# Attention stage: next-batch layer-norm moved to a hand-written step table, with per-step work reordered on the tensor, scalar and vector engines

A Trainium2 kernel in raw Bass, reviewed for correctness before it was run.

## The reference

~~~python
import numpy as np
import jax
import jax.numpy as jnp
def _softmax(x, axis=-1):
    return jax.nn.softmax(x, axis=axis)
def _gelu(x):
    return jax.nn.gelu(x, approximate=True)
def _silu(x):
    return jax.nn.silu(x)
def _sigmoid(x):
    return jax.nn.sigmoid(x)
def _layernorm(x, axis=-1, eps=1e-05):
    m = jnp.mean(x, axis=axis, keepdims=True)
    v = jnp.var(x, axis=axis, keepdims=True)
    return (x - m) / jnp.sqrt(v + eps)
def _scatter_add(tgt, idx, src, axis=0):
    return tgt.at[idx].add(src)
def _segment_sum(src, seg, n):
    return jax.ops.segment_sum(src, seg, n)
kernel_name = 'mk_adaln_d1_jaxref_r2_9c056e'
def setup_inputs(seed: int=0):
    np.random.seed(seed)
    _w = jnp.asarray
    def _L0_attn_setup():
        import jax, jax.numpy as jnp
        import numpy as np
        B, T, DM = (2, 1024, 512)
        DH = 128
        NH = DM // DH
        ROTARY_BASE = 10000.0
        def fractional_rope(x, base):
            dh = x.shape[-1]
            rot, skip = jnp.split(x, 2, axis=-1)
            width = rot.shape[-1]
            half = width // 2
            t = rot.shape[-2]
            positions = jnp.arange(t)[:, None]
            dims = jnp.arange(half)
            ang_freqs = jnp.power(base, -dims / half)[None, :]
            radians = positions * ang_freqs
            cos = jnp.cos(radians).astype(x.dtype)
            sin = jnp.sin(radians).astype(x.dtype)
            even, odd = jnp.split(rot, 2, axis=-1)
            r_even = even * cos - odd * sin
            r_odd = even * sin + odd * cos
            return jnp.concatenate([r_even, r_odd, skip], axis=-1)
        key = jax.random.key(seed)
        ks = jax.random.split(key, 5)
        scale = (1.0 / DM) ** 0.5
        x = jax.random.normal(ks[0], (B, T, DM), dtype=jnp.float32)
        wq = jax.random.normal(ks[1], (NH, DM, DH), dtype=jnp.float32) * scale
        wk = jax.random.normal(ks[2], (NH, DM, DH), dtype=jnp.float32) * scale
        wv = jax.random.normal(ks[3], (NH, DM, DH), dtype=jnp.float32) * scale
        wo = jax.random.normal(ks[4], (NH * DH, DM), dtype=jnp.float32) * (1.0 / (NH * DH)) ** 0.5
        return {'x': x, 'wq': wq, 'wk': wk, 'wv': wv, 'wo': wo}
    _L0_attn_in = _L0_attn_setup()
    def _L0_ffn_setup():
        import jax, jax.numpy as jnp
        import numpy as np
        HIDDEN = 512
        INTER = 2048
        key = jax.random.key(seed)
        k1, k2, k3, k4, k5 = jax.random.split(key, 5)
        hidden_states = jax.random.normal(k1, (4, 1024, HIDDEN), dtype=jnp.float32)
        W1 = jax.random.normal(k2, (HIDDEN, INTER), dtype=jnp.float32) * (1.0 / np.sqrt(HIDDEN))
        b1 = jax.random.normal(k3, (INTER,), dtype=jnp.float32) * 0.02
        W2 = jax.random.normal(k4, (INTER, HIDDEN), dtype=jnp.float32) * (1.0 / np.sqrt(INTER))
        b2 = jax.random.normal(k5, (HIDDEN,), dtype=jnp.float32) * 0.02
        return {'hidden_states': hidden_states, 'W1': W1, 'b1': b1, 'W2': W2, 'b2': b2}
    _L0_ffn_in = _L0_ffn_setup()
    _L0_c = _w((lambda *s: np.random.randn(*s).astype(np.float32) * 0.05)(8, 512))
    _L0_wmod = _w((lambda *s: np.random.randn(*s).astype(np.float32) * 0.05)(512, 6 * 512) * 512 ** (-0.5))
    _d = {'L0_attn_x': _L0_attn_in['x'], 'L0_attn_wq': _L0_attn_in['wq'], 'L0_attn_wk': _L0_attn_in['wk'], 'L0_attn_wv': _L0_attn_in['wv'], 'L0_attn_wo': _L0_attn_in['wo'], 'L0_ffn_W1': _L0_ffn_in['W1'], 'L0_ffn_b1': _L0_ffn_in['b1'], 'L0_ffn_W2': _L0_ffn_in['W2'], 'L0_ffn_b2': _L0_ffn_in['b2'], 'L0_c': _L0_c, 'L0_wmod': _L0_wmod}
    _x0 = _d['L0_attn_x']
    _d['L0_attn_x'] = jax.random.normal(jax.random.fold_in(jax.random.key(seed), 1), (8, 1024, 512), dtype=_x0.dtype)
    del _x0
    return _d
def reference(L0_attn_x, L0_attn_wq, L0_attn_wk, L0_attn_wv, L0_attn_wo, L0_ffn_W1, L0_ffn_b1, L0_ffn_W2, L0_ffn_b2, L0_c, L0_wmod):
    def _L0_attn_ref(x, wq, wk, wv, wo):
        import jax, jax.numpy as jnp
        import numpy as np
        B, T, DM = (2, 1024, 512)
        DH = 128
        NH = DM // DH
        ROTARY_BASE = 10000.0
        def fractional_rope(x, base):
            dh = x.shape[-1]
            rot, skip = jnp.split(x, 2, axis=-1)
            width = rot.shape[-1]
            half = width // 2
            t = rot.shape[-2]
            positions = jnp.arange(t)[:, None]
            dims = jnp.arange(half)
            ang_freqs = jnp.power(base, -dims / half)[None, :]
            radians = positions * ang_freqs
            cos = jnp.cos(radians).astype(x.dtype)
            sin = jnp.sin(radians).astype(x.dtype)
            even, odd = jnp.split(rot, 2, axis=-1)
            r_even = even * cos - odd * sin
            r_odd = even * sin + odd * cos
            return jnp.concatenate([r_even, r_odd, skip], axis=-1)
        b, t, dm = x.shape
        q = jnp.einsum('btd,hdk->bhtk', x, wq)
        k = jnp.einsum('btd,hdk->bhtk', x, wk)
        v = jnp.einsum('btd,hdk->bhtk', x, wv)
        q = fractional_rope(q, ROTARY_BASE)
        k = fractional_rope(k, ROTARY_BASE)
        inv_sqrt_dh = DH ** (-0.5)
        q = q * inv_sqrt_dh
        k = k * inv_sqrt_dh
        s = jnp.einsum('bhik,bhjk->bhij', q, k)
        i = jnp.arange(t)[:, None]
        j = jnp.arange(t)[None, :]
        mask = jnp.less(i, j).astype(s.dtype)
        s = s - 1e+30 * mask
        p = jax.nn.softmax(s, axis=-1)
        o = jnp.einsum('bhij,bhjv->bihv', p, v)
        o = jnp.reshape(o, (b, t, NH * DH))
        return jnp.einsum('bto,od->btd', o, wo)
    def _L0_ffn_ref(hidden_states, W1, b1, W2, b2):
        import jax, jax.numpy as jnp
        import numpy as np
        HIDDEN = 512
        INTER = 2048
        h = jax.nn.relu(jnp.einsum('bsh,hi->bsi', hidden_states, W1) + b1)
        return jnp.einsum('bsi,ih->bsh', h, W2) + b2
    x = L0_attn_x
    mod = (_silu(L0_c) @ L0_wmod).reshape(L0_c.shape[0], 6, 1, -1)
    sa, ca, ga, sb, cb, gb = (mod[:, 0], mod[:, 1], mod[:, 2], mod[:, 3], mod[:, 4], mod[:, 5])
    ga = (2 * (ga >= 0) - 1) * jnp.maximum(jnp.abs(ga), 0.25)
    gb = (2 * (gb >= 0) - 1) * jnp.maximum(jnp.abs(gb), 0.25)
    h = _layernorm(x, axis=-1) * (1 + ca) + sa
    x = x + ga * _L0_attn_ref(h, L0_attn_wq, L0_attn_wk, L0_attn_wv, L0_attn_wo)
    h = _layernorm(x, axis=-1) * (1 + cb) + sb
    x = x + gb * _L0_ffn_ref(h, L0_ffn_W1, L0_ffn_b1, L0_ffn_W2, L0_ffn_b2)
    return x
_drawn_inputs = setup_inputs
def setup_inputs(seed=0):
    import zlib
    import numpy as np
    out = dict(_drawn_inputs(seed))
    spreads = {}
    factors = {'L0_attn_wq': 8.0, 'L0_attn_wk': 8.0, 'L0_ffn_b1': 8.0, 'L0_ffn_b2': 8.0}
    for name, (base, spread) in spreads.items():
        noise = np.random.default_rng([zlib.crc32(name.encode()), seed]).standard_normal(out[name].shape)
        drawn = base * np.exp(spread * noise) if base else spread * noise
        out[name] = jnp.asarray(drawn.astype(out[name].dtype))
    for name, factor in factors.items():
        out[name] = (out[name] * factor).astype(out[name].dtype)
    return out
~~~

## The kernel before

This version passed the check below.

Parts that the change does not touch are left out, as marked.

~~~python
from contextlib import ExitStack
import numpy as np
import concourse.bass as bass
from concourse import mybir
F32 = mybir.dt.float32
F32R = mybir.dt.float32r
BF16 = mybir.dt.bfloat16
ALU = mybir.AluOpType
ACT = mybir.ActivationFunctionType
AX = mybir.AxisListType
P = 128
B, T, D = 8, 1024, 512
H, DH = 4, 128
INTER = 2048
KB = D // P
NT = T // P
IB = INTER // P
ROT = DH // 2
HALF = ROT // 2
QKV = 3 * DH
EPS = 1e-5
GATE_MIN = 0.25
MASKED = -1e30
STEPS = H * NT
CHUNKS = NT + NT // 2
GT = 4
GROUPS = NT // GT
SA, CA, GA, SB, CB, GB, B2G = range(7)
WO_STEP = [1, 2, 4, 5, 7, 8, 10, 11]
LN_STEP = (H - 2) * NT
LN_EVERY = 2
TAIL_STEPS = 14
def p_column(i):
    return P * (i * (i + 1) // 2)
def chunks_of(i):
    return [2 * i, 2 * i + 1] if i < NT // 2 else [NT // 2 + i]
class Step:
    def __init__(self, b, k, kind):
        self.b, self.k, self.kind = b, k, kind
        self.h, self.i = divmod(k, NT)
        self.n = b * STEPS + k
        self.scores = kind != "tail"
        self.project = self.has_project(k)
        self.natural = (kind not in ("first", "tail")) if k == 0 else self.has_project(k - 1)
        self.turn = kind != "tail" if k < 2 else self.has_project(k - 2)
        self.out = [j for j, s in enumerate(WO_STEP) if s == k] if kind != "first" else []
    def has_project(self, k):
        return self.kind in ("first", "middle") or (self.kind == "last" and k < STEPS - NT)
    def has_chunk(self, s):
        if s < NT:
            return not (self.kind == "first" and self.h == 0 or self.kind == "tail" and self.h > 0)
        return self.kind != "tail"
    def chunk_count(self, s):
        return self.b * (H * CHUNKS) + self.h * CHUNKS + s + 1 - NT
    def chunk(self, s):
        if s < 0:
            return 0, GT - 1, (self.h + 1) % 2
        if s < NT:
            return 1, s, (self.h + 1) % 2
        return 0, s - NT, self.h % 2
    def ln(self, step):
        t, rest = divmod(self.k - LN_STEP - step, LN_EVERY)
        return t if self.kind in ("first", "middle") and rest == 0 and 0 <= t < NT else None
def batch_rows(engine, body):
    body(0, "first", STEPS)
    with engine.Fori(1, B - 1) as b:
        body(b, "middle", STEPS)
    body(B - 1, "last", STEPS)
    body(B, "tail", TAIL_STEPS)
def wait_alone(engine, semaphore, value, passed, at_least):
    value = value if isinstance(value, int) else engine.to_reg(value)
    engine.wait_ge(passed, at_least)
    engine.wait_ge(semaphore, value)
def prepare(nc, t, mod_table, w):
    with ExitStack() as ctx:
        def sb(name, shape, dt=F32):
            return ctx.enter_context(nc.sbuf_tensor(name, shape, dt))
        def sem(name):
            return ctx.enter_context(nc.semaphore(name))
        stage = sb("weight_stage", [P, 2, 4, H, DH])
        wmod = sb("wmod_stage", [P, KB, 6 * D])
        mask = sb("mask", [P, P])
        c_cols = sb("c_cols", [P, KB, B])
        e_cols = sb("e_cols", [P, KB, B])
        d_cols = sb("d_cols", [P, KB, B])
        r_cols = sb("r_cols", [P, KB, B])
        silu = sb("silu", [P, KB, B])
        rows = sb("mod_rows", [B, 7, D])
        b2_rows = sb("b2_rows", [B, D])
        mag = sb("gate_magnitude", [B, 2, D])
        sign = sb("gate_sign", [B, 2, D])
        acc = [ctx.enter_context(nc.psum_tensor(f"mod_acc{r}", [P, D], F32)) for r in range(6)]
        c_in = sem("c_loaded")
        const_in = sem("tables_loaded")
        wmod_in = [sem(f"wmod{k}_loaded") for k in range(KB)]
        stage_in = [sem(f"stage{j}_loaded") for j in range(2)]
        split = sem("weights_split")
        exp_done = sem("exp_done")
        chain = sem("vector_chain")
        silu_done = sem("silu_done")
        acc_done = sem("mod_rows_multiplied")
        rows_done = sem("mod_rows_done")
        stored = sem("mod_rows_stored")
# ... lines 104 to 121 left out
        def _(act):
            for j in range(4):
                if j >= 2:
                    act.wait_ge(split, 2 * (j - 1))
                for kb in range(KB):
                    if j < 3:
                        src = sources[j][:, kb * P:(kb + 1) * P, :].rearrange("h p k -> p h k")
                        act.dma_start(stage[:, j % 2, kb, :, :], src).then_inc(stage_in[j % 2], 16)
                    else:
                        act.dma_start(stage[:, 1, kb, :, :].rearrange("p h k -> p (h k)"),
                                      t["wo"][kb * P:(kb + 1) * P, :]).then_inc(stage_in[1], 16)
# ... lines 133 to 136 left out
        def _(dve):
# ... lines 138 to 142 left out
            def weights(j):
                dve.wait_ge(stage_in[j % 2], 16 * KB * (j // 2 + 1))
                for kb in range(KB):
                    src = stage[:, j % 2, kb, :, :]
                    if j < 3:
                        hi = w["wqkv_hi"][:, kb, :, j * DH:(j + 1) * DH]
                        lo = w["wqkv_lo"][:, kb, :, j * DH:(j + 1) * DH]
                    else:
                        hi = w["wo_hi"][:, kb, :].rearrange("p (h k) -> p h k", h=H)
                        lo = w["wo_lo"][:, kb, :].rearrange("p (h k) -> p h k", h=H)
                    f = 1.0 / DH if j == 0 else 1.0
                    if f == 1.0:
                        link(dve.tensor_copy(hi, src))
                    else:
                        link(dve.tensor_scalar(hi, src, f, None, ALU.mult))
                    ins = dve.scalar_tensor_tensor(out=lo, in0=src, scalar=f, in1=hi.bitcast(F32),
                                                   op0=ALU.mult, op1=ALU.subtract)
# ... lines 160 to 163 left out
            dve.wait_ge(exp_done, 1)
            link(dve.tensor_scalar(d_cols[:], e_cols[:], 1.0, None, ALU.add))
            link(dve.reciprocal(r_cols[:], d_cols[:]))
            dve.tensor_tensor(silu[:], c_cols[:], r_cols[:], ALU.mult).then_inc(silu_done, 1)
# ... lines 168 to 172 left out
            for r in (CA, CB):
                dve.tensor_scalar(rows[:, r, :], acc[r][0:B, :], 1.0, None, ALU.add)
            for j, r in enumerate((GA, GB)):
                dve.tensor_scalar(mag[:, j, :], acc[r][0:B, :], -1.0, None, ALU.mult)
                link(dve.tensor_scalar(sign[:, j, :], acc[r][0:B, :], 0.0, 2.0, ALU.is_ge, ALU.mult))
                link(dve.tensor_tensor(mag[:, j, :], acc[r][0:B, :], mag[:, j, :], ALU.max))
                link(dve.tensor_scalar(mag[:, j, :], mag[:, j, :], GATE_MIN, None, ALU.max))
                link(dve.scalar_tensor_tensor(out=rows[:, r, :], in0=sign[:, j, :], scalar=-1.0,
                                              in1=mag[:, j, :], op0=ALU.add, op1=ALU.mult))
# ... lines 182 to 191 left out
def attention(nc, t, mod_table, x1, w):
    x_tiles = t["x"].rearrange("b (i p) d -> b i p d", p=P)
    x1_tiles = x1.rearrange("b (i p) d -> b i p d", p=P)
    with ExitStack() as ctx:
        def sb(name, shape, dt=F32):
            return ctx.enter_context(nc.sbuf_tensor(name, shape, dt))
        def psum(name, shape):
            return ctx.enter_context(nc.psum_tensor(name, shape, F32))
        def sem(name):
            return ctx.enter_context(nc.semaphore(name))
        def pair(name, shape):
            return sb(name + "_hi", shape, F32R), sb(name + "_lo", shape, F32R)
        wqkv_hi, wqkv_lo, wo_hi, wo_lo = w["wqkv_hi"], w["wqkv_lo"], w["wo_hi"], w["wo_lo"]
        ident = w["ident"]
# ... lines 206 to 277 left out
        def _(sp):
# ... lines 279 to 301 left out
            def body(b, kind, steps):
                for k in range(steps):
                    st = Step(b, k, kind)
                    if k == 1 and kind in ("first", "middle"):
                        load_ln_rows(b + 1)
                    for j in [j for j, s in enumerate(WO_STEP) if kind != "first" and s + 1 == k]:
                        store(b - 1, j)
                        if j + 2 < NT:
                            load_res(b - 1, j + 2)
                    if k == WO_STEP[-1] + 2 and kind != "tail":
                        load_ga(b)
                        load_res(b, 0)
                        load_res(b, 1)
                    t_ln = st.ln(-3)
                    if t_ln is not None:
                        load_ln(b + 1, t_ln)
            batch_rows(sp, body)
            for j in range(2):
                sp.wait_ge(x1_out[j], 16 * B * NT // 2)
        @block.tensor
        def _(pe):
            def three(out, a_hi, a_lo, b_hi, b_lo, start, stop):
                pe.matmul(out, a_hi, b_hi, start=start, stop=False)
                pe.matmul(out, a_hi, b_lo, start=False, stop=False)
                return pe.matmul(out, a_lo, b_hi, start=False, stop=stop)
            def project(b, h, i, kbs):
                if kbs[0] == 0:
# ... lines 329 to 335 left out
                if kbs[-1] == KB - 1:
                    ins.then_inc(qkv_done, 1)
            def turn(n, i):
                pe.wait_ge(rotated, n + 1)
                if not (isinstance(n, int) and n == 0):
# ... lines 341 to 343 left out
            def scores(st):
                i, par = st.i, st.h % 2
                pe.wait_ge(qk_lo_done, st.n + 1)
                if not (st.kind == "first" and st.k == 0):
                    pe.wait_ge(exp_done, st.n)
                q_cols = slice(i * P, (i + 1) * P)
# ... lines 350 to 358 left out
            def slot(st, s):
                if s < CHUNKS and st.has_chunk(s):
                    group, j, _ = st.chunk(s)
                    done = (st.b * H + st.h - (1 if group == 1 else 0)) * GROUPS + group + 1
                    pe.wait_ge(probs_done, done * (GT - 1))
                    pe.wait_ge(last_probs_done, done)
                    count = st.chunk_count(s)
                    if not (st.kind == "first" and st.h == 0 and s < NT + 2):
                        pe.wait_ge(pT_lo_done, count - 2)
                    for i in range(max(j, GT * group), GT * group + GT):
# ... lines 369 to 372 left out
                if st.has_chunk(s - 1):
                    group, j, par = st.chunk(s - 1)
                    pe.wait_ge(pT_lo_done, st.chunk_count(s - 1))
                    if j == 0 and not (st.kind == "first" and st.h == 0):
                        before = st.b * (2 * H) + 2 * st.h + (0 if group == 0 else -1)
                        pe.wait_ge(oT_done, before)
                    c0 = max(0, j - GT * group) * P
                    buf = (s - 1) % 2
                    three(o_ps[:, c0:], v_hi[:, par, j, :], v_lo[:, par, j, :],
                          pT_hi[:, buf, c0:], pT_lo[:, buf, c0:], j == 0,
                          j == GT * group + GT - 1).then_inc(pv_done, 1)
            def turn_ln(b, i):
                pe.wait_ge(normed, b * NT + i + 1)
                if not (isinstance(b, int) and b == 0 and i == 0):
                    pe.wait_ge(hT_lo_done, b * NT + i)
                if i == 0 and not (isinstance(b, int) and b <= 1):
                    pe.wait_ge(gated_done, (b - 1) * NT)
                for kb in range(KB):
                    ins = pe.transpose(mix_ps[:, kb * P:(kb + 1) * P], x_ln[:, i % 2, kb * P:(kb + 1) * P], ident[:])
                ins.then_inc(ln_turned, 1)
            def output(b, i):
                pe.wait_ge(oT_lo_done, b * NT + i + 1)
                if i == 0:
                    if not (isinstance(b, int) and b == B - 1):
                        pe.wait_ge(hT_lo_done, (b + 2) * NT)
                else:
                    pe.wait_ge(gated_done, b * NT + i)
                for h in range(H):
                    ins = three(mix_ps[:], oT_tile_hi[:, h, :], oT_tile_lo[:, h, :],
                                wo_hi[:, h, :], wo_lo[:, h, :], h == 0, h == H - 1)
                ins.then_inc(y_done, 1)
            for i in range(NT):
                turn_ln(0, i)
                if i > 0:
                    project(0, 0, i - 1, range(KB))
                if i > 1:
                    turn(i - 2, i - 2)
            project(0, 0, NT - 1, range(KB))
            def body(b, kind, steps):
                for k in range(steps):
                    st = Step(b, k, kind)
                    i = st.i
                    nb, nh = (b + 1, 0) if st.h == H - 1 else (b, st.h + 1)
                    if kind == "tail" and k >= NT:
                        for j in st.out:
                            output(b - 1, j)
                        continue
                    if st.scores:
                        scores(st)
                    todo = chunks_of(i)
                    slot(st, todo[0])
                    if st.project:
                        project(nb, nh, i, range(0, KB // 2))
                    if st.turn:
                        turn(st.n + NT - 2, (i - 2) % NT)
                    if len(todo) > 1:
                        slot(st, todo[1])
                    if st.project:
                        project(nb, nh, i, range(KB // 2, KB))
                    for j in st.out:
                        output(b - 1, j)
                    t_ln = st.ln(0)
                    if t_ln is not None:
                        turn_ln(b + 1, t_ln)
            batch_rows(pe, body)
        @block.scalar
        def _(act):
            def natural(n, i):
                act.wait_ge(qkv_done, n + 1)
                if not (isinstance(n, int) and n < 2):
                    act.wait_ge(turned, n - 1)
                    act.wait_ge(v_lo_done, n - 1)
                act.activation(nat[:, i % 2, :], qkv_ps[:, 0:QKV], ACT.Copy).then_inc(nat_copied, 1)
            def v_high(n, i, par):
                act.wait_ge(nat_copied, n + 1)
                act.activation(v_hi[:, par, i, :], nat[:, i % 2, 2 * DH:QKV], ACT.Copy).then_inc(v_hi_done, 1)
            def oT_tile_hi_of(b, i):
                act.wait_ge(oT_done, b * (2 * H) + 2 * H - 1 + i // GT)
                if not (isinstance(b, int) and b == 0 and i == 0):
                    act.wait_ge(y_done, b * NT + i)
                act.activation(oT_tile_hi[:], oT[:, :, i * P:(i + 1) * P], ACT.Copy).then_inc(oT_hi_done, 1)
            def qk_hi(n, i, par):
                act.wait_ge(turned, n + 1)
                cols = slice(i * P, (i + 1) * P)
                act.activation(qT_hi[:, cols], turn_ps[:, 0:P], ACT.Copy)
                act.activation(kT_hi[:, par, cols], turn_ps[:, P:2 * P], ACT.Copy).then_inc(qk_hi_done, 1)
            def hT_hi_of(b, i):
                act.wait_ge(ln_turned, b * NT + i + 1)
                act.activation(hT_hi[:, :, i * P:(i + 1) * P], mix_ps[:].rearrange("p (k c) -> p k c", k=KB),
                               ACT.Copy).then_inc(hT_hi_done, 1)
            def pT_hi_of(st, s):
                if s < CHUNKS and st.has_chunk(s):
                    group, j, _ = st.chunk(s)
                    c0 = max(0, j - GT * group) * P
                    act.wait_ge(pT_done, st.chunk_count(s))
                    act.activation(pT_hi[:, s % 2, c0:], pT_ps[s % 2][:, c0:], ACT.Copy).then_inc(pT_hi_done, 1)
            def attended(st, s):
                if st.has_chunk(s - 1):
                    group, _, _ = st.chunk(s - 1)
                    act.wait_ge(pv_done, st.chunk_count(s - 1))
                    head = (st.h - 1) % H
                    if head == 0 and not (st.kind == "first"):
                        act.wait_ge(oT_lo_done, (st.b - 1) * NT + (group + 1) * GT)
                    act.activation(oT[:, head, group * GT * P:(group + 1) * GT * P], o_ps[:],
                                   ACT.Copy).then_inc(oT_done, 1)
            def exps(st):
                i = st.i
                W = (i + 1) * P
                act.wait_ge(max_done, st.n + 1)
                act.activation(probs[:, p_column(i):p_column(i) + W], s_ps[:, 0:W], ACT.Exp,
                               bias=neg_max[:, i:i + 1], accum_out=row_sum[:, i:i + 1]).then_inc(exp_done, 1)
            for i in range(NT):
                hT_hi_of(0, i)
                if i > 0:
                    natural(i - 1, i - 1)
                    v_high(i - 1, i - 1, 0)
                if i > 1:
                    qk_hi(i - 2, i - 2, 0)
            natural(NT - 1, NT - 1)
            v_high(NT - 1, NT - 1, 0)
            def body(b, kind, steps):
                for k in range(steps):
                    st = Step(b, k, kind)
                    i = st.i
                    todo = chunks_of(i)
                    if st.natural:
                        natural(st.n + NT - 1, (i - 1) % NT)
                    if kind == "tail" and k > NT // 2:
                        for j in st.out:
                            oT_tile_hi_of(b - 1, j)
                        continue
                    for j in st.out:
                        oT_tile_hi_of(b - 1, j)
                    if len(todo) > 1:
                        pT_hi_of(st, todo[0])
                    if i == 0:
                        attended(st, 0)
                    if st.natural:
                        v_high(st.n + NT - 1, (i - 1) % NT, (st.h + (i > 0)) % 2)
                    if st.scores:
                        exps(st)
                    if st.turn:
                        qk_hi(st.n + NT - 2, (i - 2) % NT, (st.h + (i > 1)) % 2)
                    pT_hi_of(st, todo[-1])
                    if i == NT // 2:
                        attended(st, NT)
                    t_ln = st.ln(0)
                    if t_ln is not None:
                        hT_hi_of(b + 1, t_ln)
            batch_rows(act, body)
        @block.vector
        def _(dve):
            def ropes(n, i):
                dve.wait_ge(nat_copied, n + 1)
                if not (isinstance(n, int) and n == 0):
                    dve.wait_ge(rotated, n)
                qk = nat[:, i % 2, 0:2 * DH].rearrange("p (t c) -> p t c", t=2)
                even, odd = slice(0, HALF), slice(HALF, ROT)
                def table(name, part):
                    return w[name][:, i:i + 1, part].to_broadcast([P, 2, part.stop - part.start])
                dve.tensor_tensor(by_cos[:], qk[:, :, 0:ROT], table("cos", slice(0, ROT)), ALU.mult)
                dve.tensor_tensor(by_sin[:, :, even], qk[:, :, odd], table("sin", even), ALU.mult)
                dve.tensor_tensor(by_sin[:, :, odd], qk[:, :, even], table("sin", odd), ALU.mult).then_inc(ropes_done, 1)
            def rotate(n, i):
                dve.wait_ge(ropes_done, n + 1)
                qk = nat[:, i % 2, 0:2 * DH].rearrange("p (t c) -> p t c", t=2)
                dve.tensor_tensor(qk[:, :, 0:ROT], by_cos[:], by_sin[:], ALU.add).then_inc(rotated, 1)
            def v_low(n, i, par):
                dve.wait_ge(v_hi_done, n + 1)
                dve.tensor_tensor(v_lo[:, par, i, :], nat[:, i % 2, 2 * DH:QKV], v_hi[:, par, i, :].bitcast(F32),
                                  ALU.subtract).then_inc(v_lo_done, 1)
            def qk_lo(n, i, par):
                dve.wait_ge(qk_hi_done, n + 1)
                cols = slice(i * P, (i + 1) * P)
                dve.tensor_tensor(qT_lo[:, cols], turn_ps[:, 0:P], qT_hi[:, cols].bitcast(F32), ALU.subtract)
                dve.tensor_tensor(kT_lo[:, par, cols], turn_ps[:, P:2 * P], kT_hi[:, par, cols].bitcast(F32),
                                  ALU.subtract).then_inc(qk_lo_done, 1)
            def hT_lo_of(b, i):
                dve.wait_ge(hT_hi_done, b * NT + i + 1)
                dve.tensor_tensor(hT_lo[:, :, i * P:(i + 1) * P], mix_ps[:].rearrange("p (k c) -> p k c", k=KB),
                                  hT_hi[:, :, i * P:(i + 1) * P].bitcast(F32), ALU.subtract).then_inc(hT_lo_done, 1)
            def pT_lo_of(st, s):
                if s < CHUNKS and st.has_chunk(s):
                    group, j, _ = st.chunk(s)
                    c0 = max(0, j - GT * group) * P
                    dve.wait_ge(pT_hi_done, st.chunk_count(s))
                    dve.tensor_tensor(pT_lo[:, s % 2, c0:], pT_ps[s % 2][:, c0:], pT_hi[:, s % 2, c0:].bitcast(F32),
                                      ALU.subtract).then_inc(pT_lo_done, 1)
            def maxima(st):
# ... lines 562 to 568 left out
            def normalise(st):
                i = st.i
                dve.wait_ge(inv_done, st.n + 1)
                p = probs[:, p_column(i):p_column(i + 1)]
                dve.tensor_scalar(p, p, inv_sum[:, i:i + 1], None, ALU.mult).then_inc(last_probs_done, 1)
            def ln_stats(b, i):
                dve.wait_ge(x_ln_in[i % 2], b * (NT // 2 * 16) + (i // 2 + 1) * 16)
# ... lines 576 to 585 left out
                dve.wait_ge(scaled, b * NT + i + 1)
                dve.wait_ge(rstd_done, b * NT + i + 1)
                dve.scalar_tensor_tensor(out=x, in0=x, scalar=rstd[:, i % 2, :], in1=row_sa[:],
                                         op0=ALU.mult, op1=ALU.add).then_inc(normed, 1)
            def oT_tile_lo_of(b, i):
                dve.wait_ge(oT_hi_done, b * NT + i + 1)
                dve.tensor_tensor(oT_tile_lo[:], oT[:, :, i * P:(i + 1) * P], oT_tile_hi[:].bitcast(F32),
                                  ALU.subtract).then_inc(oT_lo_done, 1)
            def gate(b, i):
                dve.wait_ge(y_done, b * NT + i + 1)
                if i == 0:
                    dve.wait_ge(ga_in, b * 16 + 16)
                if not (isinstance(b, int) and b == 0 and i == 0):
                    dve.wait_ge(x1_done, b * NT + i)
                dve.tensor_tensor(gated[:], mix_ps[:], row_ga[:], ALU.mult).then_inc(gated_done, 1)
            ln_stats(0, 0)
            for i in range(NT):
                ln_apply(0, i)
                if i + 1 < NT:
                    ln_stats(0, i + 1)
                hT_lo_of(0, i)
                if i > 0:
                    ropes(i - 1, i - 1)
                    v_low(i - 1, i - 1, 0)
                    rotate(i - 1, i - 1)
                if i > 1:
                    qk_lo(i - 2, i - 2, 0)
            ropes(NT - 1, NT - 1)
            v_low(NT - 1, NT - 1, 0)
            rotate(NT - 1, NT - 1)
            def body(b, kind, steps):
                for k in range(steps):
                    st = Step(b, k, kind)
                    i = st.i
                    todo = chunks_of(i)
                    if kind != "first":
                        for j in [j for j, s in enumerate(WO_STEP) if s + 1 == k]:
                            gate(b - 1, j)
                    if st.scores:
                        maxima(st)
                    if len(todo) > 1:
                        pT_lo_of(st, todo[0])
                    for j in st.out:
                        oT_tile_lo_of(b - 1, j)
                    if st.natural:
                        ropes(st.n + NT - 1, (i - 1) % NT)
                    if st.scores:
                        inverse(st)
                        if i % GT == GT - 1:
                            normalise(st)
                    if kind == "tail" and k >= NT:
                        continue
                    pT_lo_of(st, todo[-1])
                    if st.turn:
                        qk_lo(st.n + NT - 2, (i - 2) % NT, (st.h + (i > 1)) % 2)
                    if st.natural:
                        v_low(st.n + NT - 1, (i - 1) % NT, (st.h + (i > 0)) % 2)
                        rotate(st.n + NT - 1, (i - 1) % NT)
                    if st.ln(0) is not None:
                        hT_lo_of(b + 1, st.ln(0))
                    if st.ln(-1) is not None:
                        ln_apply(b + 1, st.ln(-1))
                    if st.ln(-2) is not None:
                        ln_stats(b + 1, st.ln(-2))
            batch_rows(dve, body)
        @block.gpsimd
        def _(pool):
            pool.memset(minus_half[:], -0.5).then_inc(half_set, 1)
            pool.wait_ge(half_set, 1)
            def normalise(st):
                i = st.i
                wait_alone(pool, inv_done, st.n + 1, half_set, 1)
                p = probs[:, p_column(i):p_column(i + 1)]
                pool.tensor_scalar(p, p, inv_sum[:, i:i + 1], None, ALU.mult).then_inc(probs_done, 1)
            def inverse_deviation(b, i):
                wait_alone(pool, mv_done, b * NT + i + 1, half_set, 1)
                pool.tensor_scalar(rstd[:, i % 2, :], mean_var[:, i % 2, 1:2], EPS, None, ALU.add).then_inc(eps_done, 1)
                pool.wait_ge(eps_done, b * NT + i + 1)
                pool.tensor_tensor(rstd[:, i % 2, :], rstd[:, i % 2, :], minus_half[:], ALU.pow).then_inc(rstd_done, 1)
            def residual(b, i):
                pool.wait_ge(gated_done, b * NT + i + 1)
                pool.wait_ge(x_res_in[i % 2], b * (NT // 2 * 16) + (i // 2 + 1) * 16)
                x = x_res[:, i % 2, :]
                pool.tensor_tensor(x, x, gated[:], ALU.add).then_inc(x1_done, 1)
            for i in range(NT):
                inverse_deviation(0, i)
            def body(b, kind, steps):
                for k in range(steps):
                    st = Step(b, k, kind)
                    i = st.i
                    if kind != "first":
                        for j in [j for j, s in enumerate(WO_STEP) if s + 1 == k]:
                            residual(b - 1, j)
                    if st.scores and i % GT < GT - 1:
                        normalise(st)
                    t_ln = st.ln(-2)
                    if t_ln is not None:
                        inverse_deviation(b + 1, t_ln)
            batch_rows(pool, body)
def ffn(nc, t, mod_table, x1, out):
    x1_groups = x1.rearrange("b (g i p) d -> b g p i d", p=P, i=GT)
    out_groups = out.rearrange("b (g i p) d -> b g p i d", p=P, i=GT)
    N = GT * P
    LN_SLOT = [4, 7, 10, 13]
    with ExitStack() as ctx:
        def sb(name, shape, dt=F32):
            return ctx.enter_context(nc.sbuf_tensor(name, shape, dt))
        def psum(name):
            return ctx.enter_context(nc.psum_tensor(name, [P, 512], F32))
        def sem(name):
            return ctx.enter_context(nc.semaphore(name))
# ... lines 697 to 748 left out
        PIECES = 2 * KB
        def groups(engine, body):
            body(0, 0, "first")
            body(0, 1, "middle")
            with engine.Fori(1, B - 1) as b:
                body(b, 0, "middle")
                body(b, 1, "middle")
            body(B - 1, 0, "middle")
            body(B - 1, 1, "last")
        def after(b, g):
            return (b, 1) if g == 0 else (b + 1, 0)
        def tiles(b, g):
            return b * (GROUPS * GT) + g * GT
        @block.sync
        def _(sp):
# ... lines 764 to 783 left out
            for j in range(PIECES):
# ... lines 785 to 787 left out
                if j < KB:
                    src = t["W1"][j * P:(j + 1) * P, :]
                else:
                    stage = x[:, j % 2, :, :]
                    src = t["W2"].rearrange("(q i p) d -> q p i d", p=P, i=GT)[j - KB]
# ... lines 793 to 798 left out
            def body(b, g, kind):
                if kind != "first":
                    pb, pg = (b, 0) if g == 1 else (b - 1, 1)
                    store(pb, pg)
                    if g == 0:
# ... lines 804 to 814 left out
        def _(pe):
            def three(out_ps, a_hi, a_lo, b_hi, b_lo, start, stop):
                pe.matmul(out_ps, a_hi, b_hi, start=start, stop=False)
                pe.matmul(out_ps, a_hi, b_lo, start=False, stop=False)
                return pe.matmul(out_ps, a_lo, b_hi, start=False, stop=stop)
            def turn(b, g, j):
                n = tiles(b, g) + j
                pe.wait_ge(normed, n + 1)
# ... lines 823 to 852 left out
            for j in range(GT):
                turn(0, 0, j)
            def body(b, g, kind):
                for i in range(IB):
                    up(b, g, i)
                    if i > 0:
                        down(b, g, i - 1)
                    elif kind != "first":
                        pb, pg = (b, 0) if g == 1 else (b - 1, 1)
                        down(pb, pg, IB - 1)
                    if i in LN_SLOT and kind != "last":
                        turn(*after(b, g), LN_SLOT.index(i))
            groups(pe, body)
            down(B - 1, 1, IB - 1)
        @block.scalar
        def _(act):
            act.wait_ge(const_in, 32)
            def hT_hi_of(b, g, j):
                act.wait_ge(ln_turned, tiles(b, g) + j + 1)
                act.activation(hT_hi[:, g, :, j * P:(j + 1) * P], ln_ps[:].rearrange("p (k c) -> p k c", k=KB),
# ... lines 873 to 881 left out
            for j in range(GT):
                hT_hi_of(0, 0, j)
            def body(b, g, kind):
                for i in range(IB):
                    activate(b, g, i)
                    if i in LN_SLOT and kind != "last":
                        hT_hi_of(*after(b, g), LN_SLOT.index(i))
            groups(act, body)
        @block.vector
        def _(dve):
            def split_weights(j):
                dve.wait_ge(stage_in[j % 2], 16 * (j // 2 + 1))
                if j < KB:
                    src = x[:, j % 2, :, :].rearrange("p i d -> p (i d)")
                    hi, lo = w1_hi[:, j, :], w1_lo[:, j, :]
                else:
                    src = x[:, j % 2, :, :]
                    q = (j - KB) * GT
# ... lines 900 to 949 left out
            def body(b, g, kind):
                for i in range(IB):
                    a_low(b, g, i)
                    if i == 0 and kind != "first":
                        pb, pg = (b, 0) if g == 1 else (b - 1, 1)
                        for j in range(GT):
                            gate(pb, pg, j)
                    if kind != "last":
                        if i + 2 in LN_SLOT:
                            ln_stats(*after(b, g), LN_SLOT.index(i + 2))
                        if i + 1 in LN_SLOT:
                            ln_apply(*after(b, g), LN_SLOT.index(i + 1))
                        if i in LN_SLOT:
                            hT_lo_of(*after(b, g), LN_SLOT.index(i))
            groups(dve, body)
            for j in range(GT):
                gate(B - 1, 1, j)
        @block.gpsimd
        def _(pool):
            pool.memset(minus_half[:], -0.5).then_inc(half_set, 1)
            pool.wait_ge(half_set, 1)
            def inverse_deviation(b, g, j):
                n = tiles(b, g) + j
                wait_alone(pool, mv_done, n + 1, half_set, 1)
                pool.tensor_scalar(rstd[:, j % 2, :], mean_var[:, j % 2, 1:2], EPS, None, ALU.add).then_inc(eps_done, 1)
                pool.wait_ge(eps_done, n + 1)
                pool.tensor_tensor(rstd[:, j % 2, :], rstd[:, j % 2, :], minus_half[:], ALU.pow).then_inc(rstd_done, 1)
# ... lines 977 to 987 left out
            def body(b, g, kind):
                if kind != "first":
                    pb, pg = (b, 0) if g == 1 else (b - 1, 1)
                    for j in range(GT):
                        residual(pb, pg, j)
# ... lines 993 to 999 left out
def build(nc, t, out):
    mod_table = nc.dram_tensor("mod_table", [B, 7, D], F32, kind="Internal").ap()
    x1 = nc.dram_tensor("x1", [B, T, D], F32, kind="Internal").ap()
    with ExitStack() as ctx:
        def sb(name, shape, dt=F32):
            return ctx.enter_context(nc.sbuf_tensor(name, shape, dt))
# ... lines 1006 to 1014 left out
def tables():
    freqs = np.power(np.float32(10000.0), -np.arange(HALF, dtype=np.float32) / np.float32(HALF)).astype(np.float32)
    radians = np.arange(T, dtype=np.float32)[:, None] * freqs[None, :]
    cos, sin = np.cos(radians).astype(np.float32), np.sin(radians).astype(np.float32)
    by_tile = lambda a: np.ascontiguousarray(a.reshape(NT, P, ROT).transpose(1, 0, 2))
    upper = np.triu(np.ones((P, P), np.float32), 1)
    return {
        "cos": by_tile(np.concatenate([cos, cos], 1)), "sin": by_tile(np.concatenate([-sin, sin], 1)), "ident": np.eye(P, dtype=np.float32),
        "mask": upper * np.float32(MASKED),
    }
_NAMES = {"L0_attn_x": "x", "L0_attn_wq": "wq", "L0_attn_wk": "wk", "L0_attn_wv": "wv", "L0_attn_wo": "wo",
          "L0_ffn_W1": "W1", "L0_ffn_b1": "b1", "L0_ffn_W2": "W2", "L0_ffn_b2": "b2", "L0_c": "c", "L0_wmod": "wmod"}
def kernel(**inputs):
# ... lines 1028 to 1032 left out
    for short, a in {**named, **tables()}.items():
        arrays[f"in_{short}"] = a
        t[short] = nc.dram_tensor(f"in_{short}", a.shape, mybir.dt.from_np(a.dtype), kind="ExternalInput").ap()
    out = nc.dram_tensor("out", (B, T, D), F32, kind="ExternalOutput").ap()
    build(nc, t, out)
    r = run_bass_kernel_spmd(nc, [arrays], core_ids=[0])
    return r.results[0]["out"]
~~~

## The change

The attention pass prepares the next batch's normalised, transposed tiles while the current batch is still running. The change replaces the regular every-second-step schedule with an explicit `LN_STEP` list. It issues the layer-norm transpose right after a step's first probability chunk, so its copies no longer trail at the end of the step. The scalar and vector streams are rearranged to follow the tensor engine's order within a step: first chunk, V split and rotation, layer-norm tile, Q/K split, second chunk.

~~~diff
--- before.py
+++ after.py
@@ -26,10 +26,9 @@
 GT = 4
 GROUPS = NT // GT
 SA, CA, GA, SB, CB, GB, B2G = range(7)
 WO_STEP = [1, 2, 4, 5, 7, 8, 10, 11]
-LN_STEP = (H - 2) * NT
-LN_EVERY = 2
+LN_STEP = [17, 19, 20, 22, 24, 26, 28, 30]
 TAIL_STEPS = 14
 def p_column(i):
     return P * (i * (i + 1) // 2)
 def chunks_of(i):
@@ -58,10 +57,10 @@
         if s < NT:
             return 1, s, (self.h + 1) % 2
         return 0, s - NT, self.h % 2
     def ln(self, step):
-        t, rest = divmod(self.k - LN_STEP - step, LN_EVERY)
-        return t if self.kind in ("first", "middle") and rest == 0 and 0 <= t < NT else None
+        known = self.kind in ("first", "middle") and self.k - step in LN_STEP
+        return LN_STEP.index(self.k - step) if known else None
 def batch_rows(engine, body):
     body(0, "first", STEPS)
     with engine.Fori(1, B - 1) as b:
         body(b, "middle", STEPS)
@@ -420,8 +419,10 @@
                     if st.scores:
                         scores(st)
                     todo = chunks_of(i)
                     slot(st, todo[0])
+                    if st.ln(0) is not None:
+                        turn_ln(b + 1, st.ln(0))
                     if st.project:
                         project(nb, nh, i, range(0, KB // 2))
                     if st.turn:
                         turn(st.n + NT - 2, (i - 2) % NT)
@@ -430,11 +431,8 @@
                     if st.project:
                         project(nb, nh, i, range(KB // 2, KB))
                     for j in st.out:
                         output(b - 1, j)
-                    t_ln = st.ln(0)
-                    if t_ln is not None:
-                        turn_ln(b + 1, t_ln)
             batch_rows(pe, body)
         @block.scalar
         def _(act):
             def natural(n, i):
@@ -502,24 +500,23 @@
                             oT_tile_hi_of(b - 1, j)
                         continue
                     for j in st.out:
                         oT_tile_hi_of(b - 1, j)
-                    if len(todo) > 1:
-                        pT_hi_of(st, todo[0])
+                    pT_hi_of(st, todo[0])
                     if i == 0:
                         attended(st, 0)
+                    if i == NT // 2:
+                        attended(st, NT)
                     if st.natural:
                         v_high(st.n + NT - 1, (i - 1) % NT, (st.h + (i > 0)) % 2)
+                    if st.ln(0) is not None:
+                        hT_hi_of(b + 1, st.ln(0))
                     if st.scores:
                         exps(st)
                     if st.turn:
                         qk_hi(st.n + NT - 2, (i - 2) % NT, (st.h + (i > 1)) % 2)
-                    pT_hi_of(st, todo[-1])
-                    if i == NT // 2:
-                        attended(st, NT)
-                    t_ln = st.ln(0)
-                    if t_ln is not None:
-                        hT_hi_of(b + 1, t_ln)
+                    if len(todo) > 1:
+                        pT_hi_of(st, todo[1])
             batch_rows(act, body)
         @block.vector
         def _(dve):
             def ropes(n, i):
@@ -622,32 +619,30 @@
                         for j in [j for j, s in enumerate(WO_STEP) if s + 1 == k]:
                             gate(b - 1, j)
                     if st.scores:
                         maxima(st)
-                    if len(todo) > 1:
+                    if not (kind == "tail" and k > NT // 2):
                         pT_lo_of(st, todo[0])
                     for j in st.out:
                         oT_tile_lo_of(b - 1, j)
                     if st.natural:
                         ropes(st.n + NT - 1, (i - 1) % NT)
+                        v_low(st.n + NT - 1, (i - 1) % NT, (st.h + (i > 0)) % 2)
+                        rotate(st.n + NT - 1, (i - 1) % NT)
                     if st.scores:
                         inverse(st)
                         if i % GT == GT - 1:
                             normalise(st)
-                    if kind == "tail" and k >= NT:
-                        continue
-                    pT_lo_of(st, todo[-1])
-                    if st.turn:
-                        qk_lo(st.n + NT - 2, (i - 2) % NT, (st.h + (i > 1)) % 2)
-                    if st.natural:
-                        v_low(st.n + NT - 1, (i - 1) % NT, (st.h + (i > 0)) % 2)
-                        rotate(st.n + NT - 1, (i - 1) % NT)
                     if st.ln(0) is not None:
                         hT_lo_of(b + 1, st.ln(0))
                     if st.ln(-1) is not None:
                         ln_apply(b + 1, st.ln(-1))
                     if st.ln(-2) is not None:
                         ln_stats(b + 1, st.ln(-2))
+                    if st.turn:
+                        qk_lo(st.n + NT - 2, (i - 2) % NT, (st.h + (i > 1)) % 2)
+                    if len(todo) > 1 and not (kind == "tail" and k > NT // 2):
+                        pT_lo_of(st, todo[1])
             batch_rows(dve, body)
         @block.gpsimd
         def _(pool):
             pool.memset(minus_half[:], -0.5).then_inc(half_set, 1)
~~~

## The check

The check is the build for the chip, then a run in the instruction-level simulator with its race detector on. The run must end, and the outputs must be finite and agree with the reference within bounds. The ways it can end:

A. it passes
B. a data race: two accesses to the same memory (SBUF, PSUM or DRAM) that nothing orders, a PSUM bank conflict among them
C. a semaphore race: a wait that different increments can meet, or an increment or clear that is not ordered with a wait and can change what the wait sees
D. deadlock or hang: instructions wait on each other for ever, whether the build finds the cycle, the simulator stops, or the run times out
E. NaN or inf turns up in an output or on the way
F. wrong values: finite, but they differ from the reference by more than the check allows
G. a read of memory that was never written or still holds another tile's data, or an access out of bounds
H. the build refuses the kernel: no space, an operand or instruction that the hardware rules do not allow, or a check of the builder such as low-precision accumulation
I. the chip stops the program with an error

## The review, before the run

Every semaphore keeps its producer and its number of increments, so the risk lies in the new order: a wait cycle, or a reuse that the old order protected.

**hT overwritten while still read (highest risk).** `hT_hi` and `hT_lo` hold one batch. `project(b, 3, t)` reads tile t at step 16+t. `turn_ln(b+1, t)` allows the overwrite at 17, 19, 20, 22, 24, 26, 28, 30. `turn_ln` now precedes the step's projection, so tile 0 at step 16 would have been fatal; the table starts at 17. For t=0..7 the last reads are at 16..23, always at least one step earlier in PE order, and ACT waits on `ln_turned`. The new tile is needed at 24+t. The tightest case is tile 7, written at 30 and used at 31.

**mix_ps.** `turn_ln` waits for `hT_lo_done` of the previous tile, and for tile 0 on `gated_done` at `(b - 1) * NT`. The last output is at step 11 and its gate at 12. Adjacent steps 19 and 20 are fine: `hT_lo_of` for tile 1 runs in DVE step 19, before PE step 20.

**Layer-norm order with the 19/20 pair.** DVE runs stats0@15, apply0@16, stats1@17, apply1 then stats2@18, apply2@19, stats3@20. `ln_apply(t)` always precedes `ln_stats(t+1)`, as before, so `mean_var` and `rstd` with two slots remain safe. Pool follows `ln(-2)` and reaches tile 2 at step 18, before apply2 at 19. SP loads at 14, 16, 17, 19 and onward. Reloading tile 2's slot should need only tile 0's transpose at PE step 17; that load code is not shown.

**Wait cycle through exps (the place of least trust).** ACT now runs `hT_hi_of` before `exps`. DVE `inverse` therefore depends on PE `turn_ln`, which needs `normed` from DVE step k-1 and the previous tile's `hT_lo_done`. Neither comes from later in DVE step k. `maxima` is issued earlier and does not need this step's exp.

**v_low and rotate before inverse.** `v_low` needs `v_high`, which follows `pT_hi_of(todo[0])` and `attended`. Both depend on PE's first slot, whose PV needs `pT_lo` of the preceding chunk, finished by DVE step k-1. No cycle. PE `turn` needs `rotated` and `qk_lo_done` from step k-1.

**Second chunk at the end.** PE does turn, then slot `todo[1]`; ACT does `qk_hi`, then `pT_hi_of`; DVE does `qk_lo`, then `pT_lo_of`. The orders agree. Of the two `pT_lo` copies, PV of `todo[0]` needs only the early one.

**attended at i=4.** PV(7) runs in slot 8 and needs `pT_lo(7)`, last in DVE step 3. PV(8), in step 5, waits on `oT_done`. The step-4 `oT_tile_hi` is tile 2, group 0, so it does not need the group 1 copy. Head 0's copies at 8 and 12 need four and eight `oT_lo_done`; tiles 3 and 7 finish at steps 5 and 11.

**V buffers.** Step i writes next-head tile i-1 in the parity that group 1 of the previous head reads. PV of that tile is in step i//2, and `natural` waits on `qkv_done` from PE step k-1, behind it. Safe.

**pT buffers.** `T(s)` waits on `count - 2`; PV(s-2) precedes T(s) on PE. Unchanged. The PSUM skill page's same-bank collision rule is met: ACT and DVE readers of `pT_ps`, `mix_ps` and `turn_ps` are chained by `*_hi_done`.

**Tail.** Chunks 0..7 run at k=0..3 and PV(7) at k=4. The new `k > NT // 2` guards skip no real chunk, and `has_chunk(8)` is false. Without the `continue`, the later DVE calls are empty because `ln`, `turn` and `natural` are off.

**Numerics, shapes and space.** No operand, dtype or allocation changes.

Chances: A 0.88, B 0.04, C 0.01, D 0.04, E 0.005, F 0.015, G 0.005, H 0.003, I 0.002.

Forecast: A

## The result

The version passed the check.

## An earlier try

An earlier version of this change failed with a data race:

~~~text
RaceCondition: Single-core race (core 0)
WRITE(hT_hi) without proper synchronization with prior op READ(hT_hi) which is PE instruction #584, but this WRITE is only synchronized with PE instructions through #582.
Prior Instruction I-1318 :  PE Matmult out=[dt.float32@qkv_ps_set:[[512, 128], [1, 384]]] in=[dt.float32r@wqkv_lo_set+1152:[[6144, 128], [1, 384]], dt.float32r@hT_hi_set:[[4096, 128], [1, 128]]] start_tensor_calc=False stop_tensor_calc=False tile_size=(128, 128) tile_position=(0, 0) 
Current Instruction I-5543 : ACT Activation wait:S[ln_turned]>=9 out=[dt.float32r@hT_hi_set:[[4096, 128], [1024, 4], [1, 128]]] in=[dt.float32@mix_ps_set:[[512, 128], [1, 512]], 0, 1, 0] func=ActivationFunctionType.Copy  update:S[hT_hi_done]++1
~~~

From that version to this one:

~~~diff
--- before.py
+++ after.py
@@ -21,20 +21,19 @@
 EPS = 1e-5
 GATE_MIN = 0.25
 MASKED = -1e30
 STEPS = H * NT
 CHUNKS = NT + NT // 2
 GT = 4
 GROUPS = NT // GT
 SA, CA, GA, SB, CB, GB, B2G = range(7)
 WO_STEP = [1, 2, 4, 5, 7, 8, 10, 11]
-LN_STEP = (H - 2) * NT
-LN_EVERY = 2
+LN_STEP = [17, 19, 20, 22, 24, 26, 28, 30]
 TAIL_STEPS = 14
 def p_column(i):
     return P * (i * (i + 1) // 2)
 def chunks_of(i):
     return [2 * i, 2 * i + 1] if i < NT // 2 else [NT // 2 + i]
 class Step:
     def __init__(self, b, k, kind):
         self.b, self.k, self.kind = b, k, kind
         self.h, self.i = divmod(k, NT)
@@ -53,20 +52,20 @@
     def chunk_count(self, s):
         return self.b * (H * CHUNKS) + self.h * CHUNKS + s + 1 - NT
     def chunk(self, s):
         if s < 0:
             return 0, GT - 1, (self.h + 1) % 2
         if s < NT:
             return 1, s, (self.h + 1) % 2
         return 0, s - NT, self.h % 2
     def ln(self, step):
-        t, rest = divmod(self.k - LN_STEP - step, LN_EVERY)
-        return t if self.kind in ("first", "middle") and rest == 0 and 0 <= t < NT else None
+        known = self.kind in ("first", "middle") and self.k - step in LN_STEP
+        return LN_STEP.index(self.k - step) if known else None
 def batch_rows(engine, body):
     body(0, "first", STEPS)
     with engine.Fori(1, B - 1) as b:
         body(b, "middle", STEPS)
     body(B - 1, "last", STEPS)
     body(B, "tail", TAIL_STEPS)
 def wait_alone(engine, semaphore, value, passed, at_least):
     value = value if isinstance(value, int) else engine.to_reg(value)
     engine.wait_ge(passed, at_least)
~~~

## Which parts matter

Each of these was run through the same check:

- the change without its part at lines 434 to 512 (from `t_ln = st.ln(0)`) of the kernel before: deadlocked ("DeadlockException: Deadlock detected! / simulate(): machine quiescent with 17 timeline(s) still parked — deadlock: /   core 0 I-253: parked on SemWait { wait: SyncWait { sync_type: semaphore, id: 120, ant_name: Some("ln_turned"), wait_mode: sem_ge_imm, wait_value: Some(9), wait_reg: None }, receive_overhead_ns: 0 }")

## Why

**hT, tile 0 of the next batch.** This is the place the evidence decides. `hT_hi` and `hT_lo` hold one batch. The last readers of the old tile t are the matmuls of `project(nb, nh, i, ...)` for head 3, which run at steps 16 to 23, one tile per step. ACT overwrites a tile in `hT_hi_of`, whose one wait of its own is `act.wait_ge(ln_turned, b * NT + i + 1)`. The PE increment comes from the last transpose in `turn_ln`. The wait therefore covers PE work issued before `turn_ln` and nothing after it.

In the kernel before, `turn_ln` closed the step, after both halves of `project`, so tile 0 at step 16 was legal. The change moves `turn_ln` ahead of them, directly after `slot(st, todo[0])`. With the first tile still at step 16, it would be turned before `project(b, 3, 0)` had read the old data.

The earlier try did exactly this. It differs from the passing version only in the table and in `ln`. Its writer waits on `ln_turned` >= 9, which is 1 * 8 + 0 + 1: batch 1, tile 0. Its reader uses `wqkv_lo_set+1152`, which is 3 * 384: head 3, first K block. It also reads `hT_hi_set` at offset 0, which is tile 0. The write was ordered only through PE instruction #582, and the read was #584.

With `LN_STEP = [17, 19, 20, 22, 24, 26, 28, 30]`, the head-3 reads of tiles 0 to 7 fall at steps 16 to 23. Each is at least one whole step earlier in PE order than the tile's `turn_ln`, so the same semaphore now covers them. `hT_lo` follows, because DVE waits on `hT_hi_done`.

**The other end of the table.** `project(b + 1, 0, t)` needs the new tile at step 24 + t. Tile 7 is turned at step 30 and used at 31, a margin of one step. A later last entry was not run.

**The neighbouring entries 19 and 20.** `turn_ln` for tile 2 waits for `hT_lo_done` at b * 8 + 2 (b being the next batch), which DVE gives in its step 19. `normed` for tile 2 also comes from DVE step 19. Neither needs PE step 20, so the pair cannot block itself.

**ACT waiting for a layer-norm tile before `exps`.** DVE's `inverse` for step k now sits behind PE's `turn_ln` of step k. `turn_ln` needs `normed` and the previous tile's `hT_lo_done`, both from DVE step k-1 or earlier, and from batch 2 on its tile 0 also needs `gated_done`, last raised at DVE step 12. No cycle closes.

**The chunk copies.** All three engines now take the first chunk early. ACT calls `pT_hi_of(st, todo[0])` without a guard, and DVE replaces its `len(todo) > 1` test on that chunk with a test for the late tail steps, which ACT has already left by its `continue`. In steps with i >= 4, `todo` has one chunk, so this call is the only one.

The run without the part at lines 434 to 512 deadlocked. Read against the diff, that version keeps ACT's old guard on `todo[0]`, while the later deletion of `pT_hi_of(st, todo[-1])` still applies. Single-chunk steps would then issue no `pT_hi_of`. In batch 0 the first chunk is number 8, at step 4, with count 0 + 0 + 8 + 1 - 8 = 1. DVE's step 4 would wait for `pT_hi_done` >= 1, and ACT would have issued no increment before that point. PE's step 5 would wait in turn for `pT_lo_done` >= 1 and would not reach step 17. That agrees with a waiter parked at `ln_turned` >= 9. This would come from a missing increment.

**Not settled.** The deadlock text shows one of 17 parked timelines and does not name its engine. The run removed several edits together, so it shows that the rest of the change does not run without this part, not which line of it is indispensable. The waits inside `project` and `load_ln` lie in omitted lines. With `turn_ln` in its new place, no passing run had tile 1 at step 18; the earlier try placed it there but failed at tile 0.

## On a chip

The pass does not show whether the new order is faster on a chip; nothing shown measures that. The PSUM page of the Trainium skill says that two engines on one bank and quadrant at once raise an error on hardware, so clean use of `mix_ps` and `pT_ps` there rests on the semaphores in the code, and no chip run is shown.

## The review in hindsight

The review was right, and the deciding step was its first: "`turn_ln` now precedes the step's projection, so tile 0 at step 16 would have been fatal; the table starts at 17." The earlier try failed at exactly that tile with a data race on `hT_hi`. The review reached this by listing the last reads at steps 16 to 23 and comparing them with the table in PE order, and it also checked the deadline at step 31.

It also compared the second chunk's place on PE, ACT and DVE, and concluded that "The orders agree."

It marked hT as highest risk and named the wait through `exps` as the place of least trust; both held in the run. The earlier try failed at the first of these. The run with a part left out deadlocked, but read against the diff that points to a dropped chunk copy and not to the `exps` path. The review's note that the `load_ln` code is not shown was fair, since those lines are omitted.

## What to carry to other kernels

When a producer call moves earlier within a step, list the readers it used to follow: a wait on its increment covers nothing that the same engine issues after that increment. For a buffer holding one generation, compare each tile's overwrite step with its last old read and its first new read, including order inside a step. When work moves between positions on several engines, apply both ends together and check the cases where a list has a single element, because a call dropped there can leave a wait with no increment.
